# Gated sliding-window cross-attention and a top-two mixture-of-experts feed-forward layer

A Trainium2 kernel in raw Bass, and a series of changes to it. Each change is traced through the code, then its result is given.

The first block walks 64 batch rows in groups of four, computes gated windowed cross-attention, and writes the residual rows to `out` and the second normalisation to `xn_rows`. A routing block picks two experts for each token, ranks the tokens within each expert, and builds a table of row indices and probabilities for 20480 slots, 2560 per expert; an empty slot points at a zeroed trash row. The last block runs four passes of ten 512-slot tiles, two experts per pass: Pool gathers token rows by indirect DMA, PE transposes them and runs both expert layers with operands split into high and low parts, the scalar and vector engines evacuate, and Pool scatters the results into `out` with an accumulating DMA. `rows_in` and `y_sb` are double-buffered, and `h_hl` is a ring of four. Cumulative semaphores such as `xe_ps`, `ye_sb`, `g_in` and `y_out` carry the ordering between engines and DMAs within a block.

## The inputs

The reference program's inputs, by name, type and shape:

~~~text
x: float32 [64, 128, 256]
ctx_1024: float32 [64, 128, 256]
g_xattn: float32 [1]
g_ffn: float32 [1]
L0_xattn_Wq: float32 [256, 256]
L0_xattn_bq: float32 [256]
L0_xattn_Wk: float32 [256, 256]
L0_xattn_bk: float32 [256]
L0_xattn_Wv: float32 [256, 256]
L0_xattn_bv: float32 [256]
L0_xattn_Wo: float32 [256, 256]
L0_xattn_bo: float32 [256]
L0_ffn_w_g: float32 [8, 256]
L0_ffn_c_fc: float32 [8, 256, 1024]
L0_ffn_c_proj: float32 [8, 1024, 256]
~~~

## The kernel

This version passes the check below. Parts that the changes do not touch are left out, as marked.

~~~python
from contextlib import ExitStack
import concourse.bass as bass
from concourse import mybir
F32 = mybir.dt.float32
F32R = mybir.dt.float32r
F16 = mybir.dt.float16
BF16 = mybir.dt.bfloat16
I32 = mybir.dt.int32
ALU = mybir.AluOpType
ACT = mybir.ActivationFunctionType
AX = mybir.AxisListType.X
P = 128
B, S, D = 64, 128, 256
N = B * S
H, HD, W = 16, 16, 16
DC = D // P
GB = 4
GT = GB * S
NGROUP = B // GB
V4 = 4
QB = 32
KW = QB + W
SLOT = 64
KPAD = 16
KS = KPAD + S
EPS = 1e-5
E, TOPK, F = 8, 2, 1024
CAP = max(4, int(1.25 * N * TOPK / E))
NSLOT = E * CAP
ST = NSLOT // P
STE = CAP // P
MT = 512
MTE = CAP // MT
SUB = MT // P
FC = F // P
TRASH = P
SPARE = 2 * SUB
NEG = -1.0e30
C_ID, C_BAND, C_VM, C_TRI, C_ONE = 0, 128, 128 + 512, 128 + 512 + 4, 128 + 512 + 4 + 128
C_I128 = C_ONE + 128
C_I160 = C_I128 + 128
C_TOK = C_I160 + ST
C_E8 = C_TOK + TOPK * B
C_PB = C_E8 + E
C_END = C_PB + 1
def cnt(k, r, per=1):
    return k * (8 * per) + (r + 1) * per
def gcnt(k, r, per=1):
    return k * (2 * per) + (r // 4 + 1) * per
def build_kernel(nc, x, ctxT, gx, gf, wqT, bq, wkT, bk, wvT, bv, woP, bo, wgT, w1, w2, consts, out):
    ctx = ExitStack()
    with ctx:
        def sb(name, shape, dt=F32):
            return ctx.enter_context(nc.sbuf_tensor(name, shape, dt))
        def sem(name):
            return ctx.enter_context(nc.semaphore(name))
        xn_rows = nc.dram_tensor("xn_rows", [N + TRASH, D], F32, kind="Internal").ap()
        cst = sb("cst", [P, C_END])
        ident = cst[:, C_ID:C_ID + P]
        vmask = cst[:, C_VM:C_VM + V4]
        tok_id = cst[:, C_TOK:C_TOK + TOPK * B]
        e_iota = cst[:, C_E8:C_E8 + E]
        identb = sb("identb", [P, P], BF16)
        bandb = sb("bandb", [P, 512], BF16)
        gates = sb("gates", [P, 2])
        gtanh = sb("gtanh", [P, 2])
        logits = sb("logits", [P, B, E])
        att = ctx.enter_context(ExitStack())
        def sa(name, shape, dt=F32):
            return att.enter_context(nc.sbuf_tensor(name, shape, dt))
        def pa(name, shape, dt=F32):
            return att.enter_context(nc.psum_tensor(name, shape, dt))
# ... lines 73 to 140 left out
        def isint(k):
            return isinstance(k, int)
        def valid(k, r, lag):
            return not isint(k) or (8 * k + r - lag >= 0 and 8 * k + r - lag < B)
        LAGS = 3
        def schedule(eng, step):
            for r in range(4):
                step(0, r)
            with eng.Fori(0, (NGROUP - 2) // 2) as k:
                for r in range(4, 12):
                    step(k, r)
            for r in range(4, 8 + LAGS):
                step((NGROUP - 2) // 2, r)
        def has_next(k, r):
            return not isint(k) or 8 * k + r < B - 4
        block = att.enter_context(nc.Block())
        @block.sync
        def _(sp):
            sp.dma_start(cst[:, :], consts).then_inc(const_in, 16)
            sp.dma_start(gates[:, 0:1], gx.rearrange("(a n) -> a n", a=1).broadcast_to([P, 1])).then_inc(bias_in, 16)
            sp.dma_start(gates[:, 1:2], gf.rearrange("(a n) -> a n", a=1).broadcast_to([P, 1])).then_inc(bias_in, 16)
            sp.dma_start(gbo[:, :], bo.rearrange("(a n) -> a n", a=1).broadcast_to([P, D])).then_inc(bias_in, 16)
            sp.dma_start(bqk[:, 0, :], bq).then_inc(bias_in, 16)
            sp.dma_start(bqk[:, 1, :], bk).then_inc(bias_in, 16)
            sp.dma_start(bv_raw[:, :], bv.rearrange("(a n) -> a n", a=1)).then_inc(bias_in, 16)
            sp.dma_start(xg[:, 0], x_g[0]).then_inc(x_in[0], 16)
            for n, w in enumerate((wqT, wkT, wvT)):
                sp.dma_start(w_raw[:, n], w.rearrange("(c p) n -> p c n", p=P)).then_inc(weights_in, 16)
            sp.dma_start(cg[:, 0], c_g[0]).then_inc(c_in[0], 16)
            sp.dma_start(wo_sb[:, :, :], woP).then_inc(weights_in, 16)
            sp.dma_start(wg_sb[:, :, :], wgT.rearrange("(c p) e -> p c e", p=P)).then_inc(weights_in, 16)
            sp.dma_start(xg[:, 1], x_g[1]).then_inc(x_in[1], 16)
            sp.dma_start(cg[:, 1], c_g[1]).then_inc(c_in[1], 16)
            sp.wait_ge(init_pool, 1)
            sp.dma_start(xn_rows[N:N + TRASH, :], zrow[:, :]).then_inc(zero_out, 16)
            sp.dma_start(out[N:N + TRASH, :], zrow[:, :]).then_inc(zero_out, 16)
            def shift_v(k, r):
                g = (r // 4) % 2
                sp.wait_ge(v_hi, gcnt(k, r))
                sp.wait_ge(v_lo, gcnt(k, r))
                sp.dma_start(vw[QB:P, g, 0], vw[0:P - QB, g, 1]).then_inc(v_shift[g], 16)
            sp.wait_ge(init_dve, 3)
            shift_v(0, 0)
            def step(k, r):
                g = (r // 4) % 2
                if r % 4 == 0 and (not isint(k) or 8 * k + r < B - 8):
                    nxt = (2 * k + r // 4 + 2) % NGROUP
                    sp.wait_ge(xn_done, gcnt(k, r))
                    sp.wait_ge(xb_done, gcnt(k, r))
                    sp.dma_start(xg[:, g], x_g[nxt]).then_inc(x_in[g], 16)
                    sp.wait_ge(c_hi, gcnt(k, r))
                    sp.wait_ge(c_lo, gcnt(k, r))
                    sp.dma_start(cg[:, g], c_g[nxt]).then_inc(c_in[g], 16)
                if valid(k, r, 2):
                    b = r % 2
                    row = (8 * k + r - 2) * S
                    sp.wait_ge(x1_done, cnt(k, r - 2))
                    sp.dma_start(out[bass.ds(row, S), :], x1[:, b]).then_inc(x1_out[b], 16)
                    sp.wait_ge(xn2_done, cnt(k, r - 2))
                    sp.dma_start(xn_rows[bass.ds(row, S), :], xn2[:, b]).then_inc(xn2_out[b], 16)
                if r % 4 == 3 and has_next(k, r):
                    shift_v(k, r + 4)
            schedule(sp, step)
            for b in range(2):
                sp.wait_ge(x1_out[b], 16 * (B // 2))
                sp.wait_ge(xn2_out[b], 16 * (B // 2))
            sp.wait_ge(zero_out, 32)
            for g in range(2):
                sp.wait_ge(x_in[g], 16 * 8)
                sp.wait_ge(c_in[g], 16 * 8)
        @block.gpsimd
        def _(pool):
            pool.memset(zrow[:, :], 0.0).then_inc(init_pool, 1)
            pool.memset(mhalf[:, :], -0.5)
            pool.memset(eps_t[:, :], EPS)
            pool.memset(es[:, :, :, :], 0.0).then_inc(init_pool, 1)
            pool.wait_ge(init_act, 1)
            pool.wait_ge(bias_in, 16 * 6)
            pool.tensor_scalar(gbo[:, :], gbo[:, :], gtanh[:, 0:1], None, ALU.mult).then_inc(init_pool, 1)
            pool.wait_ge(init_pool, 3)
            def split_c(k, r):
                g = (r // 4) % 2
                pool.wait_ge(c_hi, gcnt(k, r))
                pool.tensor_tensor(c_hl[:, 1], cg[:, g], c_hl[:, 0].bitcast(F32), ALU.subtract).then_inc(c_lo, 1)
            def add_xb(k, r):
                g = (r // 4) % 2
                pool.wait_ge(x_in[g], 16 * (k + r // 8 + 1))
                pool.tensor_tensor(xb[:, g], xg[:, g], gbo[:, :].unsqueeze(1).to_broadcast([P, GB, D]), ALU.add).then_inc(xb_done, 1)
            def rstd_in(k, r):
                pool.wait_ge(dve_ln, gcnt(k, r, 2))
                pool.tensor_tensor(var_e[:, :], mv[:, :, 1], eps_t[:, :], ALU.add).then_inc(var_done, 1)
                pool.wait_ge(var_done, gcnt(k, r))
                pool.tensor_tensor(rstd[:, :], var_e[:, :], mhalf[:, 0:GB], ALU.pow).then_inc(rstd_done, 1)
            rstd_in(0, 0)
            split_c(0, 0)
            add_xb(0, 0)
            rstd_in(0, 4)
            def step(k, r):
                if has_next(k, r):
                    if r % 4 == 0:
                        split_c(k, r + 4)
                    if r % 4 == 2:
                        if not isint(k) or r >= 4:
                            pool.wait_ge(x1_done, cnt(k, r - 3))
                        add_xb(k, r + 4)
                if valid(k, r, 2):
                    pool.wait_ge(st2_done, cnt(k, r - 2, 2))
                    pool.tensor_tensor(var_e2[:, :], mv2[:, 1:2], eps_t[:, 0:1], ALU.add).then_inc(var2_done, 1)
                    pool.wait_ge(var2_done, cnt(k, r - 2))
                    pool.tensor_tensor(rstd2[:, :], var_e2[:, :], mhalf[:, 0:1], ALU.pow).then_inc(rstd2_done, 1)
                if r % 4 == 3 and has_next(k, r) and (not isint(k) or 8 * k + r < B - 8):
                    rstd_in(k, r + 5)
            schedule(pool, step)
        @block.scalar
        def _(act):
            act.wait_ge(bias_in, 16 * 6)
            act.activation(gtanh[:, :], gates[:, :], ACT.Tanh).then_inc(init_act, 1)
            act.wait_ge(weights_in, 16 * 5)
            act.activation(w_hl[:, :, 0], w_raw[:, :], ACT.Copy).then_inc(init_act, 1)
            act.activation(bv_hl[:, 0], bv_raw[:, :], ACT.Copy).then_inc(init_act, 1)
            def prep(k, r, part):
                g = (r // 4) % 2
                if part == 0:
                    act.wait_ge(c_in[g], 16 * (k + r // 8 + 1))
                    if not isint(k) or r >= 4:
                        act.wait_ge(v_ps, gcnt(k, r - 4))
                    act.activation(c_hl[:, 0], cg[:, g], ACT.Copy).then_inc(c_hi, 1)
                    act.wait_ge(xT_ps, gcnt(k, r))
                    act.activation(xT_hl[:, 0], ps_g[:, :, :], ACT.Copy).then_inc(xT_hi, 1)
                if part == 1:
                    act.wait_ge(q_ps, gcnt(k, r))
                    if not isint(k) or r >= 4:
                        act.wait_ge(qd_done, gcnt(k, r - 4))
                    for c in range(DC):
                        i = act.activation(q_hl[:, 0, c], ps_g[:, c], ACT.Identity, bias=bqk[:, 0, c:c + 1])
                    i.then_inc(q_hi, 1)
                if part == 2:
                    act.wait_ge(k_ps, gcnt(k, r))
                    if k_first(k, r):
                        act.wait_ge(init_dve, 3)
                    for c in range(DC):
                        i = act.activation(kT[:, g, 0, c, :, KPAD:KS], ps_g[:, c].rearrange("p (b s) -> p b s", b=GB),
                                           ACT.Identity, bias=bqk[:, 1, c:c + 1])
                    i.then_inc(k_hi, 1)
                if part == 3:
                    act.wait_ge(v_ps, gcnt(k, r))
                    act.activation(vw[:, g, 1, 0], ps_g[:, :, :].rearrange("p a (b d) -> p (a b) d", d=D), ACT.Copy).then_inc(v_hi, 1)
            def k_first(k, r):
                return isint(k) and k == 0 and r < 8
            for part in range(4):
                prep(0, 0, part)
            def step(k, r):
                if valid(k, r, 0):
                    act.wait_ge(s_sub, cnt(k, r))
                    win = es[:, r % 2, :, SLOT - KW:SLOT]
                    act.activation(win, win, ACT.Exp, scale=HD ** -0.5).then_inc(e_done, 1)
                if valid(k, r, 1):
                    act.wait_ge(pT_ps, cnt(k, r - 1))
                    act.activation(pT[:, 0], ps_p[:, :, :].rearrange("p a (b n) -> p (a b) n", n=P), ACT.Copy).then_inc(pT_hi, 1)
                if valid(k, r, 2):
                    act.wait_ge(oT_ps, cnt(k, r - 2))
                    act.activation(oT[:, :, :, :], ps_o[0:64, :].rearrange("p (q v s) -> p v q s", q=4, v=V4), ACT.Copy).then_inc(oT_done, 1)
                if valid(k, r, 3):
                    act.wait_ge(x2T_ps, cnt(k, r - 3))
                    act.activation(x2T[:, :, :], ps_m[:, D:2 * D].rearrange("p (c n) -> p c n", c=DC), ACT.Copy).then_inc(x2T_done, 1)
                if has_next(k, r):
                    prep(k, r + 4, r % 4)
            schedule(act, step)
# ... lines 309 to 385 left out
            def turn_p(k, r):
                pe.wait_ge(e_done, cnt(k, r))
                if not isint(k) or r >= 1:
                    pe.wait_ge(o_done, cnt(k, r - 1))
                for n in range(8):
                    i = pe.transpose(ps_p[:, n // 4, (n % 4) * P:(n % 4 + 1) * P],
                                     es[:, r % 2, 2 * n:2 * n + 2].rearrange("p a s -> p (a s)"), ident)
                i.then_inc(pT_ps, 1)
            def turn_o(k, r):
                o = osb[:, :, :].rearrange("p (j a h c) d -> p j a (h c d)", j=2, h=2, a=2)
                for qb in range(4):
                    i = pe.transpose(ps_o[0:64, qb * P:(qb + 1) * P], o[:, qb // 2, qb % 2], ident)
                i.then_inc(oT_ps, 1)
# ... lines 399 to 421 left out
            def project_o(k, r):
                pe.wait_ge(oT_done, cnt(k, r))
                if not isint(k) or r >= 1:
                    pe.wait_ge(x2T_done, cnt(k, r - 1))
                for v in range(V4):
                    i = pe.matmul(ps_m[:, 0:D], oT[:, v].rearrange("p q s -> p (q s)"), wo_sb[:, v], start=(v == 0), stop=(v == V4 - 1))
                i.then_inc(y_ps, 1)
            def turn_x2(k, r):
                for c in range(DC):
                    i = pe.transpose(ps_m[:, D + c * P:D + (c + 1) * P], xn2[:, r % 2, c * P:(c + 1) * P], ident)
                i.then_inc(x2T_ps, 1)
            def route(k, r):
                pe.wait_ge(x2T_done, cnt(k, r))
                if not isint(k) or r >= 1:
                    pe.wait_ge(lg_done, cnt(k, r - 1))
                for c in range(DC):
                    i = pe.matmul(ps_s[:, 0, SLOT - E:SLOT], x2T[:, c], wg_sb[:, c], start=(c == 0), stop=(c == DC - 1))
                i.then_inc(lg_ps, 1)
# ... lines 440 to 463 left out
        def _(dve):
# ... lines 465 to 470 left out
            dve.tensor_copy(identb[:, :], ident)
            dve.tensor_copy(bandb[:, :], cst[:, C_BAND:C_BAND + 512]).then_inc(init_dve, 1)
            dve.wait_ge(init_act, 3)
            dve.tensor_tensor(w_hl[:, :, 1], w_raw[:, :], w_hl[:, :, 0].bitcast(F32), ALU.subtract).then_inc(init_dve, 1)
            dve.tensor_tensor(bv_hl[:, 1], bv_raw[:, :], bv_hl[:, 0].bitcast(F32), ALU.subtract).then_inc(init_dve, 1)
            def norm_in(k, r):
                g = (r // 4) % 2
                dve.wait_ge(x_in[g], 16 * (k + r // 8 + 1))
                for b in range(GB):
                    i = dve.bn_stats(stat[:, b], xg[:, g, b])
                i.then_inc(dve_ln, 1)
            def aggregate_in(k, r):
                for b in range(GB):
                    i = dve.bn_aggr(mv[:, b], stat[:, b])
                i.then_inc(dve_ln, 1)
            def norm_out(k, r):
                g = (r // 4) % 2
                dve.wait_ge(rstd_done, gcnt(k, r))
                if not isint(k) or r >= 4:
                    dve.wait_ge(xT_ps, gcnt(k, r - 4))
                for b in range(GB):
                    i = dve.tensor_scalar(xn[:, b], xg[:, g, b], mv[:, b, 0:1], rstd[:, b:b + 1], ALU.subtract, ALU.mult)
                i.then_inc(xn_done, 1)
            def prep(k, r, part):
                g = (r // 4) % 2
                if part == 0:
                    norm_out(k, r)
                    dve.wait_ge(xT_hi, gcnt(k, r))
                    dve.tensor_tensor(xT_hl[:, 1], ps_g[:, :, :], xT_hl[:, 0].bitcast(F32), ALU.subtract).then_inc(xT_lo, 1)
                if part == 1:
                    dve.wait_ge(q_hi, gcnt(k, r))
# ... lines 502 to 517 left out
                if part == 3:
                    dve.wait_ge(v_hi, gcnt(k, r))
                    dve.tensor_tensor(vw[:, g, 1, 1], ps_g[:, :, :].rearrange("p a (b d) -> p (a b) d", d=D), vw[:, g, 1, 0],
                                      ALU.subtract).then_inc(v_lo, 1)
            norm_in(0, 0)
            dve.wait_ge(dve_ln, 1)
# ... lines 524 to 529 left out
            def soft(k, r):
# ... lines 531 to 538 left out
                dve.tensor_tensor(es[:, r % 2, :, SLOT - KW:SLOT], sc, mx[:, :].unsqueeze(2).to_broadcast([P, 16, KW]),
                                  ALU.subtract).then_inc(s_sub, 1)
            def low_p(k, r):
                dve.wait_ge(pT_hi, cnt(k, r))
                dve.tensor_tensor(pT[:, 1], ps_p[:, :, :].rearrange("p a (b n) -> p (a b) n", n=P), pT[:, 0], ALU.subtract).then_inc(pT_lo, 1)
            def take_o(k, r):
                dve.wait_ge(o_ps, cnt(k, r))
# ... lines 546 to 557 left out
            def residual(k, r):
                b, g = r % 2, (r // 4) % 2
                dve.wait_ge(y_ps, cnt(k, r))
                dve.wait_ge(xb_done, gcnt(k, r))
                if not isint(k) or r >= 2:
                    dve.wait_ge(x1_out[b], 16 * (4 * k + r // 2))
                dve.scalar_tensor_tensor(out=x1[:, b], in0=ps_m[:, 0:D], scalar=gtanh[:, 0:1], in1=xb[:, g, r % 4],
                                         op0=ALU.mult, op1=ALU.add).then_inc(x1_done, 1)
                dve.wait_ge(x1_done, cnt(k, r))
                dve.bn_stats(stat2[:, :], x1[:, b]).then_inc(st2_done, 1)
            def aggregate2(k, r):
                dve.bn_aggr(mv2[:, :], stat2[:, :]).then_inc(st2_done, 1)
            def norm2(k, r):
                b = r % 2
                dve.wait_ge(rstd2_done, cnt(k, r))
                if not isint(k) or r >= 2:
                    dve.wait_ge(xn2_out[b], 16 * (4 * k + r // 2))
                    dve.wait_ge(x2T_ps, cnt(k, r - 2))
                dve.tensor_scalar(xn2[:, b], x1[:, b], mv2[:, 0:1], rstd2[:, 0:1], ALU.subtract, ALU.mult).then_inc(xn2_done, 1)
            def keep_logits(k, r):
                dve.wait_ge(lg_ps, cnt(k, r))
                dve.tensor_copy(logits[:, bass.ds(8 * k + r, 1)].rearrange("p a e -> p (a e)"), ps_s[:, 0, SLOT - E:SLOT]).then_inc(lg_done, 1)
# ... lines 580 to 607 left out
def route_and_experts(nc, ctx, cst, gtanh, logits, xn_rows, w1, w2, out):
    def sb(name, shape, dt=F32):
        return ctx.enter_context(nc.sbuf_tensor(name, shape, dt))
    def sem(name):
        return ctx.enter_context(nc.semaphore(name))
    ident = cst[:, C_ID:C_ID + P]
    KT = TOPK * B
# ... lines 615 to 618 left out
    NPIECE = 8
    PIECE = 2 * DC * F // NPIECE
# ... lines 621 to 623 left out
    def load_weights(sp, e):
        sp.dma_start(w_raw[:, 0].rearrange("p (c f) -> p c f", c=DC), w1_e[e]).then_inc(raw_in, 16)
        sp.dma_start(w_raw[:, 1].rearrange("p (c d) -> p c d", c=FC), w2_e[e]).then_inc(raw_in, 16)
    def piece(t, n):
        return t.rearrange("p l n -> p (l n)")[:, n * PIECE:(n + 1) * PIECE]
    def split_hi(act, buf, n):
        return act.activation(piece(w_hl[:, buf, 0], n), piece(w_raw[:, :], n), ACT.Copy)
    def split_lo(eng, buf, n):
        return eng.tensor_tensor(piece(w_hl[:, buf, 1], n), piece(w_raw[:, :], n), piece(w_hl[:, buf, 0], n).bitcast(F32), ALU.subtract)
    with ExitStack() as rt:
        def sr(name, shape, dt=F32):
            return rt.enter_context(nc.sbuf_tensor(name, shape, dt))
# ... lines 636 to 651 left out
        NB = 4
        at_row = sr("at_row", [P, NB, P])
        at_col = sr("at_col", [P, NB, 2 * ST])
        ps_pre = rt.enter_context(nc.psum_tensor("ps_pre", [P, 2, 512], F32))
        ps_tot = rt.enter_context(nc.psum_tensor("ps_tot", [P, 2, 512], F32))
        ps_tab = rt.enter_context(nc.psum_tensor("ps_tab", [P, 512], F32))
# ... lines 658 to 660 left out
        def bc(ap):
            return ap.unsqueeze(2).to_broadcast([P, B, E])
        block = rt.enter_context(nc.Block())
        @block.sync
        def _(sp):
            load_weights(sp, 0)
        @block.gpsimd
        def _(pool):
            for n in range(NPIECE):
                pool.wait_ge(w_hi, n + 1)
                split_lo(pool, 0, n).then_inc(w_lo, 1)
        @block.scalar
        def _(act):
            act.wait_ge(raw_in, 32)
            for n in range(NPIECE):
                split_hi(act, 0, n).then_inc(w_hi, 1)
            act.wait_ge(dlt_done, 1)
            act.activation(ex[:, :], dlt[:, :], ACT.Exp).then_inc(exp_done, 1)
        @block.vector
        def _(dve):
            count = [0]
            def then(ins):
                count[0] += 1
                ins.then_inc(seq, 1)
                dve.wait_ge(seq, count[0])
# ... lines 686 to 688 left out
            for k in range(TOPK):
                then(dve.tensor_reduce(top[:, k], src, AX, ALU.max))
                then(dve.tensor_tensor(tmp[:, :, :], src, bc(top[:, k]), ALU.is_equal))
                then(dve.scalar_tensor_tensor(out=tmp[:, :, :], in0=tmp[:, :, :], scalar=-float(E),
                                              in1=io8[:, :].unsqueeze(1).to_broadcast([P, B, E]), op0=ALU.mult, op1=ALU.add))
                then(dve.tensor_reduce(eid[:, k], tmp[:, :, :], AX, ALU.min))
                then(dve.tensor_tensor(oh[:, k], iota, bc(eid[:, k]), ALU.is_equal))
                if k == 0:
                    then(dve.scalar_tensor_tensor(out=lg2[:, :, :], in0=oh[:, 0], scalar=-3.0e38, in1=src, op0=ALU.mult, op1=ALU.add))
                    src = lg2[:, :, :]
            dve.tensor_tensor(dlt[:, :], top[:, 1], top[:, 0], ALU.subtract).then_inc(dlt_done, 1)
            dve.wait_ge(exp_done, 1)
            then(dve.tensor_scalar(den[:, :], ex[:, :], 1.0, None, ALU.add))
            then(dve.reciprocal(inv[:, :], den[:, :]))
            then(dve.tensor_scalar(prob[:, 0], inv[:, :], gtanh[:, 1:2], None, ALU.mult))
            then(dve.tensor_tensor(prob[:, 1], prob[:, 0], ex[:, :], ALU.mult))
            dve.wait_ge(sums_ps, 1)
            then(dve.tensor_copy(tot[:, :, :].rearrange("p t e -> p (t e)"), ps_tot[:, :, :].rearrange("p a b -> p (a b)")))
            a, d = tot, 1
            n = 0
            while d < KT:
                b = sc[n % 2]
                dve.tensor_copy(b[:, 0:d], a[:, 0:d])
                then(dve.tensor_tensor(b[:, d:KT], a[:, d:KT], a[:, 0:KT - d], ALU.add))
                a, d, n = b, 2 * d, n + 1
            b = sc[n % 2]
            then(dve.tensor_tensor(b[:, :, :], a[:, :, :], tot[:, :, :], ALU.subtract))
            flat = b[:, :, :].rearrange("p t e -> p (t e)")
            then(dve.tensor_tensor(flat, ps_pre[:, :, :].rearrange("p a b -> p (a b)"), flat, ALU.add))
            then(dve.tensor_tensor(b[:, :, :], b[:, :, :], oh[:, :, :, :].rearrange("p k t e -> p (k t) e"), ALU.mult))
            then(dve.tensor_reduce(rank[:, :], b[:, :, :], AX, ALU.add))
            then(dve.tensor_scalar(valid_t[:, :], rank[:, :], float(CAP), None, ALU.is_lt))
            then(dve.scalar_tensor_tensor(out=slot_f[:, :], in0=eid[:, :, :].rearrange("p k t -> p (k t)"), scalar=float(CAP), in1=rank[:, :],
                                          op0=ALU.mult, op1=ALU.add))
            then(dve.tensor_copy(slot_i[:, :], slot_f[:, :]))
            dve.tensor_scalar(hi_i[:, :], slot_i[:, :], 7, None, ALU.arith_shift_right)
            then(dve.tensor_scalar(lo_i[:, :], slot_i[:, :], P - 1, None, ALU.bitwise_and))
            dve.tensor_copy(hi_f[:, :], hi_i[:, :])
            then(dve.tensor_copy(lo_f[:, :], lo_i[:, :]))
            then(dve.scalar_tensor_tensor(out=hi_f[:, :], in0=hi_f[:, :], scalar=1.0, in1=valid_t[:, :], op0=ALU.add, op1=ALU.mult))
            dve.tensor_scalar(hi_f[:, :], hi_f[:, :], -1.0, None, ALU.add)
            dve.tensor_tensor(tokv[:, :], cst[:, C_TOK:C_TOK + KT], lo_f[:, :], ALU.subtract)
            then(dve.tensor_tensor(pval[:, :], prob[:, :, :].rearrange("p k t -> p (k t)"), valid_t[:, :], ALU.mult))
            def hot(t, j):
                dve.tensor_scalar(at_row[:, j], cst[:, C_I128:C_I128 + P], lo_f[:, bass.ds(t, 1)], None, ALU.is_equal)
                dve.tensor_scalar(at_col[:, j, 0:ST], cst[:, C_I160:C_I160 + ST], hi_f[:, bass.ds(t, 1)], tokv[:, bass.ds(t, 1)],
                                  ALU.is_equal, ALU.mult)
                dve.tensor_scalar(at_col[:, j, ST:2 * ST], cst[:, C_I160:C_I160 + ST], hi_f[:, bass.ds(t, 1)], pval[:, bass.ds(t, 1)],
                                  ALU.is_equal, ALU.mult).then_inc(hot_done, 1)
            for j in range(NB):
                hot(j, j)
            with dve.Fori(1, KT // NB) as q:
                for j in range(NB):
                    dve.wait_ge(hot_used, NB * q - NB + j + 1)
                    hot(NB * q + j, j)
            dve.wait_ge(table_ps, 1)
            dve.tensor_copy(p_all[:, 0:ST], ps_tab[:, ST:2 * ST])
            dve.memset(p_all[:, ST:ST + SPARE], 0.0)
            dve.tensor_scalar(idx_all[:, 0:ST], ps_tab[:, 0:ST], cst[:, C_PB:C_PB + 1], None, ALU.add)
            dve.tensor_copy(idx_all[:, ST:ST + SPARE], cst[:, C_PB:C_PB + 1].to_broadcast([P, SPARE]))
        @block.tensor
        def _(pe):
            pe.wait_ge(dlt_done, 1)
            for k in range(TOPK):
                rows = oh[:, k].rearrange("p t e -> p (t e)")
                pe.matmul(ps_pre[:, k], cst[:, C_TRI:C_TRI + P], rows, start=True, stop=True)
                i = pe.matmul(ps_tot[:, k], cst[:, C_ONE:C_ONE + P], rows, start=True, stop=True)
            i.then_inc(sums_ps, 1)
            def place(n, j, first, last):
                pe.wait_ge(hot_done, n)
                return pe.matmul(ps_tab[:, 0:2 * ST], at_row[:, j], at_col[:, j], start=first, stop=last)
            for j in range(NB):
                place(j + 1, j, j == 0, False).then_inc(hot_used, 1)
            with pe.Fori(1, KT // NB - 1) as q:
                for j in range(NB):
                    place(NB * q + j + 1, j, False, False).then_inc(hot_used, 1)
            for j in range(NB):
                i = place(KT - NB + j + 1, j, False, j == NB - 1)
            i.then_inc(table_ps, 1)
    RM = 2 * MTE
    idx_st = sb("idx_st", [P, RM, SUB], I32)
    p_st = sb("p_st", [P, RM, SUB])
    rows_in = sb("rows_in", [P, 2, SUB, D])
    xT = sb("xe_T", [P, 2, 2, DC, MT], F32R)
    r_sb = sb("r_sb", [P, 2, MT])
    sq_sb = sb("sq_sb", [P, 2, MT])
    HR = 4
    h_hl = sb("h_hl", [P, HR, 2, MT], F32R)
    y_sb = sb("y_sb", [P, 2, SUB, D])
    ps_x = ctx.enter_context(nc.psum_tensor("pe_x", [P, DC, 512], F32))
    ps_h = ctx.enter_context(nc.psum_tensor("pe_h", [P, 2, 512], F32))
    ps_y = ctx.enter_context(nc.psum_tensor("pe_y", [P, SUB, 512], F32))
    gate_t = sb("gate_t", [P, 1])
    staged, gate_done = sem("staged"), sem("gate_done")
    g_in = [sem(f"g_in{i}") for i in range(2)]
    xe_ps, xe_hi, xe_lo = sem("xe_ps"), sem("xe_hi"), sem("xe_lo")
    h_ps, relu_done, sq_done, h_hi, h_lo, g2_done = sem("h_ps"), sem("relu_done"), sem("sq_done"), sem("h_hi"), sem("h_lo"), sem("g2_done")
    ye_ps, ye_sb, y_out = sem("ye_ps"), sem("ye_sb"), sem("y_out")
    def mc(k, r):
        return k * RM + (r + 1)
    def nch(k, r, f):
        return k * (RM * FC) + (r * FC + f + 1)
    def later(k, r, n):
        return k, r + n
    block = ctx.enter_context(nc.Block())
    @block.sync
    def _(sp):
        with sp.Fori(0, E // 2) as k:
            for h in range(2):
                sp.wait_ge(w_hi, (2 * k + h + 1) * NPIECE)
                sp.wait_ge(w_lo, (2 * k + h + 1) * NPIECE)
                load_weights(sp, (2 * k + h + 1) % E)
        sp.wait_ge(raw_in, 32 * (E + 1))
    @block.gpsimd
    def _(pool):
        def gate(k, r, n):
            if not (isinstance(k, int) and r == 0 and n == 0):
                pool.wait_ge(gate_done, k * (5 * RM) + 5 * r + n)
            pool.tensor_tensor(gate_t[:, :], ident[:, 0:1], ident[:, 0:1], ALU.add).then_inc(gate_done, 1)
        def gather(k, r, first=False):
            b = r % 2
            pool.wait_ge(staged, mc(k, r))
            if not first:
                pool.wait_ge(xe_ps, mc(k, r) - 2)
                gate(k, r - 1, 0)
            for s in range(SUB):
                pool.indirect_dma_start(rows_in[:, b, s], None, xn_rows,
                                        bass.IndirectOffsetOnAxis(ap=idx_st[:, r % RM, s:s + 1], axis=0)).then_inc(g_in[b], 16)
        def scatter(k, r):
            for s in range(SUB):
                pool.wait_ge(ye_sb, 4 * mc(k, r) - 3 + s)
                pool.wait_ge(y_out, 64 * mc(k, r) - 64 + 16 * s)
                gate(k, r, s + 1)
                pool.indirect_dma_start(out, bass.IndirectOffsetOnAxis(ap=idx_st[:, r % RM, s:s + 1], axis=0),
                                        y_sb[:, r % 2, s], None, compute_op=ALU.add).then_inc(y_out, 16)
        gather(0, 0, True)
        with pool.Fori(0, E // 2) as k:
            for r in range(RM):
                gather(k, r + 1)
                if r % MTE in (1, 2):
                    for n in range(4):
                        m = (r % MTE - 1) * 4 + n
                        pool.wait_ge(w_hi, (2 * k + r // MTE + 1) * NPIECE + m + 1)
                        split_lo(pool, 1 - r // MTE, m).then_inc(w_lo, 1)
                scatter(k, r)
        pool.wait_ge(y_out, 16 * ST)
        pool.wait_ge(g_in[0], 64 * (NSLOT // MT // 2 + 1))
        pool.wait_ge(g_in[1], 64 * (NSLOT // MT // 2))
    @block.scalar
    def _(act):
        def x_hi(k, r):
            act.wait_ge(xe_ps, mc(k, r))
            act.activation(xT[:, r % 2, 0], ps_x[:, :, :], ACT.Copy).then_inc(xe_hi, 1)
        def evac(k, r):
            for s in range(SUB):
                if s < SUB - 1:
                    act.wait_ge(ye_ps, (SUB - 1) * (mc(k, r) - 1) + s + 1)
                else:
                    act.wait_ge(g2_done, nch(k, r, FC - 1))
                act.activation(y_sb[:, r % 2, s], ps_y[:, s, 0:D], ACT.Copy, scale=p_st[:, r, s:s + 1]).then_inc(ye_sb, 1)
        x_hi(0, 0)
        with act.Fori(0, E // 2) as k:
            for r in range(RM):
                for f in range(FC):
                    n = r * FC + f
                    if f == 2 and r > 0:
                        if r > 1:
                            act.wait_ge(y_out, 64 * mc(k, r - 3))
                        else:
                            act.wait_ge(y_out, 64 * RM * k)
                        evac(k, r - 1)
                    act.wait_ge(h_ps, nch(k, r, f))
                    if n >= 2:
                        act.wait_ge(sq_done, nch(k, r, f) - 2)
                    act.activation(r_sb[:, f % 2], ps_h[:, f % 2], ACT.Relu).then_inc(relu_done, 1)
                    act.wait_ge(relu_done, nch(k, r, f))
                    if n >= HR:
                        act.wait_ge(g2_done, nch(k, r, f) - HR)
                    act.activation(h_hl[:, f % HR, 0], r_sb[:, f % 2], ACT.Square).then_inc(h_hi, 1)
                    if f == 5:
                        x_hi(k, r + 1)
                    if r % MTE == 1:
                        if f == 0:
                            act.wait_ge(raw_in, 32 * (2 * k + r // MTE + 2))
                        split_hi(act, 1 - r // MTE, f).then_inc(w_hi, 1)
            act.wait_ge(y_out, 64 * mc(k, RM - 3))
            evac(k, RM - 1)
    @block.tensor
    def _(pe):
        def turn(k, r):
            b = r % 2
            pe.wait_ge(g_in[b], 64 * (MTE * k + r // 2 + 1))
            if not (isinstance(k, int) and r == 0):
                pe.wait_ge(xe_lo, mc(k, r) - 1)
            for c in range(DC):
                for s in range(SUB):
                    i = pe.transpose(ps_x[:, c, s * P:(s + 1) * P], rows_in[:, b, s, c * P:(c + 1) * P], ident)
            i.then_inc(xe_ps, 1)
        def first_layer(k, r, f):
            e = r // MTE
            if f == 0:
                pe.wait_ge(xe_hi, mc(k, r))
                pe.wait_ge(xe_lo, mc(k, r))
                if r % MTE == 0:
                    pe.wait_ge(w_hi, (2 * k + e + 1) * NPIECE)
                    pe.wait_ge(w_lo, (2 * k + e + 1) * NPIECE)
            if r * FC + f >= 2:
                pe.wait_ge(relu_done, nch(k, r, f) - 2)
            n = 0
            for c in range(DC):
                for w, a in ((0, 0), (0, 1), (1, 0)):
                    i = pe.matmul(ps_h[:, f % 2], w_hl[:, e, w, 0, c * F + f * P:c * F + (f + 1) * P], xT[:, r % 2, a, c],
                                  start=(n == 0), stop=(n == 3 * DC - 1))
                    n += 1
            i.then_inc(h_ps, 1)
        def second_layer(k, r, f):
            e = r // MTE
            pe.wait_ge(h_hi, nch(k, r, f))
            pe.wait_ge(h_lo, nch(k, r, f))
            for s in range(SUB):
                if f == 0 and r > 0:
                    pe.wait_ge(ye_sb, 4 * mc(k, r - 1) - 3 + s)
                if f == 0 and r == 0 and s == 0:
                    pe.wait_ge(ye_sb, 4 * RM * k)
                for a, w in ((0, 0), (0, 1), (1, 0)):
                    i = pe.matmul(ps_y[:, s, 0:D], h_hl[:, f % HR, a, s * P:(s + 1) * P], w_hl[:, e, w, 1, f * D:(f + 1) * D],
                                  start=(f == 0 and a == 0 and w == 0), stop=(f == FC - 1 and a == 1))
                if f == FC - 1 and s < SUB - 1:
                    i.then_inc(ye_ps, 1)
            i.then_inc(g2_done, 1)
        LAG = 2
        turn(0, 0)
        with pe.Fori(0, E // 2) as k:
            for r in range(RM):
                for f in range(FC):
                    first_layer(k, r, f)
                    if f == 4:
                        turn(k, r + 1)
                    n = r * FC + f - LAG
                    if n >= 0:
                        second_layer(k, n // FC, n % FC)
            for n in range(RM * FC - LAG, RM * FC):
                second_layer(k, n // FC, n % FC)
    @block.vector
    def _(dve):
        def stage(k, r):
            dve.tensor_copy(p_st[:, r % RM], p_all[:, bass.ds((k * RM + r) * SUB, SUB)])
            dve.tensor_copy(idx_st[:, r % RM], idx_all[:, bass.ds((k * RM + r) * SUB, SUB)]).then_inc(staged, 1)
        def x_lo(k, r):
            dve.wait_ge(xe_hi, mc(k, r))
            dve.tensor_tensor(xT[:, r % 2, 1], ps_x[:, :, :], xT[:, r % 2, 0].bitcast(F32), ALU.subtract).then_inc(xe_lo, 1)
        stage(0, 0)
        stage(0, 1)
        x_lo(0, 0)
        with dve.Fori(0, E // 2) as k:
            for r in range(RM):
                for f in range(FC):
                    n = r * FC + f
                    dve.wait_ge(relu_done, nch(k, r, f))
                    dve.tensor_tensor(sq_sb[:, f % 2], r_sb[:, f % 2], r_sb[:, f % 2], ALU.mult).then_inc(sq_done, 1)
                    dve.wait_ge(sq_done, nch(k, r, f))
                    dve.wait_ge(h_hi, nch(k, r, f))
                    dve.tensor_tensor(h_hl[:, f % HR, 1], sq_sb[:, f % 2], h_hl[:, f % HR, 0].bitcast(F32), ALU.subtract).then_inc(h_lo, 1)
                    if f == 3:
                        stage(k, r + 2)
                    if f == 5:
                        x_lo(k, r + 1)
def pack_constants():
    import numpy as np
    c = np.zeros((P, C_END), np.float32)
    p = np.arange(P)
    c[:, C_ID:C_ID + P] = np.eye(P)
    q = p % QB
    for half_block in range(8):
        par, j = half_block // 4, half_block % 2
        qb = 2 * j + par
        k = np.arange(KW)
        ok = (k[None] >= q[:, None] + 1) & (k[None] <= q[:, None] + W)
        if qb == 0:
            ok &= (k[None] - q[:, None] - 1) <= q[:, None]
        c[:, C_BAND + half_block * SLOT:C_BAND + half_block * SLOT + KW] = np.where(ok, 0.0, NEG)
    c[:, C_VM:C_VM + V4] = ((p[:, None] % 64) // 16) == np.arange(V4)[None]
    c[:, C_TRI:C_TRI + P] = p[:, None] < p[None]
    c[:, C_ONE:C_ONE + P] = 1.0
    c[:, C_I128:C_I128 + P] = p[None]
    c[:, C_I160:C_I160 + ST] = np.arange(ST)[None]
    c[:, C_TOK:C_TOK + TOPK * B] = (np.arange(TOPK * B)[None] % B) * S + p[:, None] - N
    c[:, C_E8:C_E8 + E] = np.arange(E)[None]
    c[:, C_PB] = p + N
    return c
def kernel(x, ctx_1024, g_xattn, g_ffn, L0_xattn_Wq, L0_xattn_bq, L0_xattn_Wk, L0_xattn_bk, L0_xattn_Wv, L0_xattn_bv,
           L0_xattn_Wo, L0_xattn_bo, L0_ffn_w_g, L0_ffn_c_fc, L0_ffn_c_proj):
    import numpy as np
    import concourse.bacc as bacc
    from concourse.bass_utils import run_bass_kernel_spmd
    def lay(a, *steps):
        a = np.asarray(a)
        for kind, how in steps:
            a = a.reshape(how) if kind == "reshape" else a.transpose(how)
        return np.ascontiguousarray(a)
    arrays = {
        "x": lay(x, ("reshape", (N, D))),
        "ctxT": lay(ctx_1024, ("reshape", (N, D)), ("turn", (1, 0))),
        "gx": lay(g_xattn),
        "gf": lay(g_ffn),
        "wqT": lay(L0_xattn_Wq, ("turn", (1, 0))),
        "bq": lay(L0_xattn_bq, ("reshape", (DC, P)), ("turn", (1, 0))),
        "wkT": lay(L0_xattn_Wk, ("turn", (1, 0))),
        "bk": lay(L0_xattn_bk, ("reshape", (DC, P)), ("turn", (1, 0))),
        "wvT": lay(L0_xattn_Wv, ("turn", (1, 0))),
        "bv": lay(L0_xattn_bv),
        "woP": lay(L0_xattn_Wo, ("turn", (1, 0)), ("reshape", (DC, 2, V4, HD, D)), ("turn", (1, 0, 3, 2, 4)), ("reshape", (64, V4, D))),
        "bo": lay(L0_xattn_bo),
        "wgT": lay(L0_ffn_w_g, ("turn", (1, 0))),
        "w1": lay(L0_ffn_c_fc),
        "w2": lay(L0_ffn_c_proj),
        "consts": pack_constants(),
    }
    nc = bacc.Bacc("TRN2", target_bir_lowering=False, num_devices=1)
    args = [nc.dram_tensor(f"in_{n}", a.shape, mybir.dt.from_np(a.dtype), kind="ExternalInput").ap() for n, a in arrays.items()]
    args.append(nc.dram_tensor("out_rows", (N + TRASH, D), F32, kind="ExternalOutput").ap())
    build_kernel(nc, *args)
    r = run_bass_kernel_spmd(nc, [{f"in_{n}": a for n, a in arrays.items()}], core_ids=[0])
    return r.results[0]["out_rows"][:N].reshape(B, S, D)
~~~

## The check

Each version is built for the chip and then run in the instruction-level simulator with its race detector on. The run must end, and the outputs must be finite and agree with the reference within bounds. A version can fail by a data race (a PSUM bank conflict among them), a semaphore race, a deadlock, NaN or inf, wrong values, a read of memory that it has not written, or a refusal by the build. The simulator fills memory that was never written with NaN and refuses most reads of bytes that still belong to an earlier tile.

## Change 1, to the kernel above

~~~diff
--- before.py
+++ after.py
@@ -778,18 +778,18 @@
     ps_x = ctx.enter_context(nc.psum_tensor("pe_x", [P, DC, 512], F32))
     ps_h = ctx.enter_context(nc.psum_tensor("pe_h", [P, 2, 512], F32))
     ps_y = ctx.enter_context(nc.psum_tensor("pe_y", [P, SUB, 512], F32))
-    gate_t = sb("gate_t", [P, 1])
+    gate_t = sb("gate_t", [P, 3])
     staged, gate_done = sem("staged"), sem("gate_done")
     g_in = [sem(f"g_in{i}") for i in range(2)]
     xe_ps, xe_hi, xe_lo = sem("xe_ps"), sem("xe_hi"), sem("xe_lo")
     h_ps, relu_done, sq_done, h_hi, h_lo, g2_done = sem("h_ps"), sem("relu_done"), sem("sq_done"), sem("h_hi"), sem("h_lo"), sem("g2_done")
     ye_ps, ye_sb, y_out = sem("ye_ps"), sem("ye_sb"), sem("y_out")
+    X0 = 1
+    GATES = 5 * RM + 1
     def mc(k, r):
         return k * RM + (r + 1)
     def nch(k, r, f):
         return k * (RM * FC) + (r * FC + f + 1)
-    def later(k, r, n):
-        return k, r + n
     block = ctx.enter_context(nc.Block())
     @block.sync
     def _(sp):
@@ -802,25 +802,26 @@
     @block.gpsimd
     def _(pool):
         def gate(k, r, n):
-            if not (isinstance(k, int) and r == 0 and n == 0):
-                pool.wait_ge(gate_done, k * (5 * RM) + 5 * r + n)
-            pool.tensor_tensor(gate_t[:, :], ident[:, 0:1], ident[:, 0:1], ALU.add).then_inc(gate_done, 1)
+            pool.wait_ge(gate_done, k * GATES + (5 * r + n + 1))
+            pool.tensor_tensor(gate_t[:, 0:1], ident[:, 0:1], ident[:, 0:1], ALU.add).then_inc(gate_done, 1)
         def gather(k, r, first=False):
             b = r % 2
             pool.wait_ge(staged, mc(k, r))
             if not first:
-                pool.wait_ge(xe_ps, mc(k, r) - 2)
+                pool.wait_ge(xe_ps, X0 + mc(k, r) - 2)
                 gate(k, r - 1, 0)
             for s in range(SUB):
                 pool.indirect_dma_start(rows_in[:, b, s], None, xn_rows,
                                         bass.IndirectOffsetOnAxis(ap=idx_st[:, r % RM, s:s + 1], axis=0)).then_inc(g_in[b], 16)
         def scatter(k, r):
             for s in range(SUB):
-                pool.wait_ge(ye_sb, 4 * mc(k, r) - 3 + s)
-                pool.wait_ge(y_out, 64 * mc(k, r) - 64 + 16 * s)
+                pool.wait_ge(ye_sb, X0 + 4 * mc(k, r) - 3 + s)
+                if r > 0 or s > 0:
+                    pool.wait_ge(y_out, 64 * mc(k, r) - 64 + 16 * s)
                 gate(k, r, s + 1)
                 pool.indirect_dma_start(out, bass.IndirectOffsetOnAxis(ap=idx_st[:, r % RM, s:s + 1], axis=0),
                                         y_sb[:, r % 2, s], None, compute_op=ALU.add).then_inc(y_out, 16)
+        pool.tensor_tensor(gate_t[:, 0:1], ident[:, 0:1], ident[:, 0:1], ALU.add).then_inc(gate_done, 1)
         gather(0, 0, True)
         with pool.Fori(0, E // 2) as k:
             for r in range(RM):
@@ -831,13 +832,15 @@
                         pool.wait_ge(w_hi, (2 * k + r // MTE + 1) * NPIECE + m + 1)
                         split_lo(pool, 1 - r // MTE, m).then_inc(w_lo, 1)
                 scatter(k, r)
+            pool.wait_ge(y_out, 64 * mc(k, RM - 1))
+            gate(k, RM, 0)
         pool.wait_ge(y_out, 16 * ST)
         pool.wait_ge(g_in[0], 64 * (NSLOT // MT // 2 + 1))
         pool.wait_ge(g_in[1], 64 * (NSLOT // MT // 2))
     @block.scalar
     def _(act):
         def x_hi(k, r):
-            act.wait_ge(xe_ps, mc(k, r))
+            act.wait_ge(xe_ps, X0 + mc(k, r))
             act.activation(xT[:, r % 2, 0], ps_x[:, :, :], ACT.Copy).then_inc(xe_hi, 1)
         def evac(k, r):
             for s in range(SUB):
@@ -846,6 +849,7 @@
                 else:
                     act.wait_ge(g2_done, nch(k, r, FC - 1))
                 act.activation(y_sb[:, r % 2, s], ps_y[:, s, 0:D], ACT.Copy, scale=p_st[:, r, s:s + 1]).then_inc(ye_sb, 1)
+        act.activation(gate_t[:, 2:3], ident[:, 0:1], ACT.Copy).then_inc(ye_sb, X0)
         x_hi(0, 0)
         with act.Fori(0, E // 2) as k:
             for r in range(RM):
@@ -855,7 +859,7 @@
                         if r > 1:
                             act.wait_ge(y_out, 64 * mc(k, r - 3))
                         else:
-                            act.wait_ge(y_out, 64 * RM * k)
+                            act.wait_ge(gate_done, X0 + k * GATES)
                         evac(k, r - 1)
                     act.wait_ge(h_ps, nch(k, r, f))
                     if n >= 2:
@@ -907,9 +911,9 @@
             pe.wait_ge(h_lo, nch(k, r, f))
             for s in range(SUB):
                 if f == 0 and r > 0:
-                    pe.wait_ge(ye_sb, 4 * mc(k, r - 1) - 3 + s)
+                    pe.wait_ge(ye_sb, X0 + 4 * mc(k, r - 1) - 3 + s)
                 if f == 0 and r == 0 and s == 0:
-                    pe.wait_ge(ye_sb, 4 * RM * k)
+                    pe.wait_ge(ye_sb, X0 + k * (4 * RM))
                 for a, w in ((0, 0), (0, 1), (1, 0)):
                     i = pe.matmul(ps_y[:, s, 0:D], h_hl[:, f % HR, a, s * P:(s + 1) * P], w_hl[:, e, w, 1, f * D:(f + 1) * D],
                                   start=(f == 0 and a == 0 and w == 0), stop=(f == FC - 1 and a == 1))
@@ -917,6 +921,7 @@
                     i.then_inc(ye_ps, 1)
             i.then_inc(g2_done, 1)
         LAG = 2
+        pe.transpose(ps_h[:, 0, 0:P], ident, ident).then_inc(xe_ps, X0)
         turn(0, 0)
         with pe.Fori(0, E // 2) as k:
             for r in range(RM):
~~~

The change offsets `xe_ps`, `ye_sb` and `gate_done` by one early increment each, closes every pass with a `y_out` wait and an extra gate, and makes `evac(k, 0)` wait on `gate_done`. Two things are to be checked: whether `gate_done` reaches `X0 + k * GATES` only after all earlier passes' scatters have landed, and whether every wait on `xe_ps` and `ye_sb` counts the added increment.

Pool's first instruction raises `gate_done` to 1. Each pass then runs 10 gather gates, 40 scatter gates and the closing `gate(k, RM, 0)`, which makes `GATES` = 51, and every gate waits for the count its predecessor left. So 1 + 51k is produced by the closing gate of pass k - 1. That gate stands behind a `y_out` wait of 640k, 40 DMAs times 16 for each of k passes, and no later scatter has been issued, so all of them have landed. The same wait covers r = 0, s = 0, where `scatter` skips its own.

With the early transpose counted, `turn(k, r)` leaves `xe_ps` at 1 + mc(k, r). `x_hi` waits for exactly that, and `gather` for two less, which is the previous reader of its `rows_in` half. Copy s of `evac(k, r)` leaves `ye_sb` at 1 + 4 * mc(k, r) - 3 + s, the value in `scatter` and `second_layer`; at r = 0 the wait 1 + 40k names the last copy of the previous pass. The scratch writes of Pool and the scalar engine use separate columns of `gate_t`, so they do not meet; the early transpose writes `ps_h[:, 0, 0:P]`, which PE itself later overwrites, in program order, with a matmul that has `start` set.

Verdict: it passes the check.

Result: the version passed the check.

## Change 2, on top of change 1

~~~diff
--- before.py
+++ after.py
@@ -816,8 +816,8 @@
         def scatter(k, r):
             for s in range(SUB):
                 pool.wait_ge(ye_sb, X0 + 4 * mc(k, r) - 3 + s)
-                if r > 0 or s > 0:
-                    pool.wait_ge(y_out, 64 * mc(k, r) - 64 + 16 * s)
+                if r % MTE == 0 and r > 0 and s == 0:
+                    pool.wait_ge(y_out, 64 * mc(k, r - 1))
                 gate(k, r, s + 1)
                 pool.indirect_dma_start(out, bass.IndirectOffsetOnAxis(ap=idx_st[:, r % RM, s:s + 1], axis=0),
                                         y_sb[:, r % 2, s], None, compute_op=ALU.add).then_inc(y_out, 16)
~~~

The change removes the `y_out` wait before each scatter DMA, keeping one only where a pass's second expert begins. Two things are to be checked: whether scatter DMAs that may now be in flight together never accumulate into the same row of `out`, trash rows included, and whether `y_out` at `64 * mc(k, r - 3)` still proves that tile's scatters have finished reading `y_sb`.

`idx_all[:, 0:ST]` is `ps_tab` plus the one column `C_PB`, which holds `p + N`. An empty slot has 0 in `ps_tab`, so in every column it names row N + p. At most 16384 of the 20480 slots are filled, so some expert has at least 512 empty ones. Slots follow rank, so these include the whole last tile of that expert, r % MTE = 4, and its four DMAs all name rows N to N + 127.

For that tile the new condition is false at every s. The `ye_sb` wait covers `evac` but not this tile's DMA s = 0, and `gate` is a Pool add, so DMA s = 1 starts while s = 0 may be unfinished. The DMA page of the Trainium skill says an accumulate reads its destination and writes later with nothing holding the bytes. The two race on `out`. On a chip only additions of zero to rows dropped by `[:N]` could be lost; the detector still counts the race.

`y_sb` holds: `evac(k, r - 1)` follows `turn(k, r)`, whose full `g_in` count covers gathers queued behind `scatter(k, r - 3)`, and their completion on each engine means its earlier reads are done.

Verdict: it fails with a data race.

Result: the version failed with a data race.

~~~text
RaceCondition: Single-core race (core 0)
READ(out_rows) without proper synchronization with prior op WRITE(out_rows) that updates y_out to 272, but this READ only waited on y_out >= 256. Both are SDMA packets (numbered per (queue, engine) ring, over the whole run, in the order their producers registered them): prior is packet #40 on SWDGE queue 0 (qPoolDynamic) engine 0; current is packet #41 on SWDGE queue 0 (qPoolDynamic) engine 0: same ring (engine 0), but no packet from #40 up to (not including) #41 carries DMB, and a bit on the later packet itself orders nothing before it. Remedy: DMB on the earlier packet (or one between them)  [cut]
[cut]
~~~

## Change 3, on top of change 1

~~~diff
--- before.py
+++ after.py
@@ -33,7 +33,7 @@
 MTE = CAP // MT
 SUB = MT // P
 FC = F // P
-TRASH = P
+TRASH = CAP
 SPARE = 2 * SUB
 NEG = -1.0e30
 C_ID, C_BAND, C_VM, C_TRI, C_ONE = 0, 128, 128 + 512, 128 + 512 + 4, 128 + 512 + 4 + 128
@@ -42,7 +42,7 @@
 C_TOK = C_I160 + ST
 C_E8 = C_TOK + TOPK * B
 C_PB = C_E8 + E
-C_END = C_PB + 1
+C_END = C_PB + ST + SPARE
 def cnt(k, r, per=1):
     return k * (8 * per) + (r + 1) * per
 def gcnt(k, r, per=1):
@@ -172,8 +172,9 @@
             sp.dma_start(xg[:, 1], x_g[1]).then_inc(x_in[1], 16)
             sp.dma_start(cg[:, 1], c_g[1]).then_inc(c_in[1], 16)
             sp.wait_ge(init_pool, 1)
-            sp.dma_start(xn_rows[N:N + TRASH, :], zrow[:, :]).then_inc(zero_out, 16)
-            sp.dma_start(out[N:N + TRASH, :], zrow[:, :]).then_inc(zero_out, 16)
+            for rows in (xn_rows, out):
+                sp.dma_start(rows[N:N + TRASH, :].rearrange("(t p) d -> p t d", p=P),
+                             zrow[:, :].unsqueeze(1).to_broadcast([P, STE, D])).then_inc(zero_out, 16)
             def shift_v(k, r):
                 g = (r // 4) % 2
                 sp.wait_ge(v_hi, gcnt(k, r))
@@ -727,7 +728,7 @@
             then(dve.tensor_copy(lo_f[:, :], lo_i[:, :]))
             then(dve.scalar_tensor_tensor(out=hi_f[:, :], in0=hi_f[:, :], scalar=1.0, in1=valid_t[:, :], op0=ALU.add, op1=ALU.mult))
             dve.tensor_scalar(hi_f[:, :], hi_f[:, :], -1.0, None, ALU.add)
-            dve.tensor_tensor(tokv[:, :], cst[:, C_TOK:C_TOK + KT], lo_f[:, :], ALU.subtract)
+            dve.tensor_tensor(tokv[:, :], cst[:, C_TOK:C_TOK + KT], rank[:, :], ALU.subtract)
             then(dve.tensor_tensor(pval[:, :], prob[:, :, :].rearrange("p k t -> p (k t)"), valid_t[:, :], ALU.mult))
             def hot(t, j):
                 dve.tensor_scalar(at_row[:, j], cst[:, C_I128:C_I128 + P], lo_f[:, bass.ds(t, 1)], None, ALU.is_equal)
@@ -744,8 +745,8 @@
             dve.wait_ge(table_ps, 1)
             dve.tensor_copy(p_all[:, 0:ST], ps_tab[:, ST:2 * ST])
             dve.memset(p_all[:, ST:ST + SPARE], 0.0)
-            dve.tensor_scalar(idx_all[:, 0:ST], ps_tab[:, 0:ST], cst[:, C_PB:C_PB + 1], None, ALU.add)
-            dve.tensor_copy(idx_all[:, ST:ST + SPARE], cst[:, C_PB:C_PB + 1].to_broadcast([P, SPARE]))
+            dve.tensor_tensor(idx_all[:, 0:ST], ps_tab[:, 0:ST], cst[:, C_PB:C_PB + ST], ALU.add)
+            dve.tensor_copy(idx_all[:, ST:ST + SPARE], cst[:, C_PB + ST:C_PB + ST + SPARE])
         @block.tensor
         def _(pe):
             pe.wait_ge(dlt_done, 1)
@@ -809,23 +810,24 @@
             pool.wait_ge(staged, mc(k, r))
             if not first:
                 pool.wait_ge(xe_ps, X0 + mc(k, r) - 2)
-                gate(k, r - 1, 0)
+                gate(k, r - 2, 0)
             for s in range(SUB):
                 pool.indirect_dma_start(rows_in[:, b, s], None, xn_rows,
                                         bass.IndirectOffsetOnAxis(ap=idx_st[:, r % RM, s:s + 1], axis=0)).then_inc(g_in[b], 16)
         def scatter(k, r):
             for s in range(SUB):
                 pool.wait_ge(ye_sb, X0 + 4 * mc(k, r) - 3 + s)
-                if r > 0 or s > 0:
-                    pool.wait_ge(y_out, 64 * mc(k, r) - 64 + 16 * s)
+                if r % MTE == 0 and r > 0 and s == 0:
+                    pool.wait_ge(y_out, 64 * mc(k, r - 1))
                 gate(k, r, s + 1)
                 pool.indirect_dma_start(out, bass.IndirectOffsetOnAxis(ap=idx_st[:, r % RM, s:s + 1], axis=0),
                                         y_sb[:, r % 2, s], None, compute_op=ALU.add).then_inc(y_out, 16)
         pool.tensor_tensor(gate_t[:, 0:1], ident[:, 0:1], ident[:, 0:1], ALU.add).then_inc(gate_done, 1)
         gather(0, 0, True)
+        gather(0, 1, True)
         with pool.Fori(0, E // 2) as k:
             for r in range(RM):
-                gather(k, r + 1)
+                gather(k, r + 2)
                 if r % MTE in (1, 2):
                     for n in range(4):
                         m = (r % MTE - 1) * 4 + n
@@ -836,7 +838,7 @@
             gate(k, RM, 0)
         pool.wait_ge(y_out, 16 * ST)
         pool.wait_ge(g_in[0], 64 * (NSLOT // MT // 2 + 1))
-        pool.wait_ge(g_in[1], 64 * (NSLOT // MT // 2))
+        pool.wait_ge(g_in[1], 64 * (NSLOT // MT // 2 + 1))
     @block.scalar
     def _(act):
         def x_hi(k, r):
@@ -979,7 +981,7 @@
     c[:, C_I160:C_I160 + ST] = np.arange(ST)[None]
     c[:, C_TOK:C_TOK + TOPK * B] = (np.arange(TOPK * B)[None] % B) * S + p[:, None] - N
     c[:, C_E8:C_E8 + E] = np.arange(E)[None]
-    c[:, C_PB] = p + N
+    c[:, C_PB:C_END] = N + (np.arange(ST + SPARE)[None] % STE) * P + p[:, None]
     return c
 def kernel(x, ctx_1024, g_xattn, g_ffn, L0_xattn_Wq, L0_xattn_bq, L0_xattn_Wk, L0_xattn_bk, L0_xattn_Wv, L0_xattn_bv,
            L0_xattn_Wo, L0_xattn_bo, L0_ffn_w_g, L0_ffn_c_fc, L0_ffn_c_proj):
~~~

The change gives each slot of an expert its own trash row, issues gathers two tiles ahead, and lets one expert's scatters overlap. Two things are to be checked: whether `y_out` at `64 * mc(k, r - 3)` proves that tile's scatters have finished reading `y_sb` before `evac` rewrites it, and whether `tokv` less `rank` plus the `C_PB` columns gives the right row in `idx_all`.

Tile r - 3's scatters bring `y_out` to 64 * mc(k, r - 3), but one expert's scatters now overlap, so tile r - 2's increments could fill that sum early. A second order closes this. `gather(k, r)` is issued after `scatter(k, r - 3)` on the same Pool queue, and `turn(k, r)` waits for its full `g_in` count from all 16 engines. The DMA page of the Trainium skill states that when a later descriptor of an engine's queue completes, earlier ones have finished reading. `evac(k, r - 1)` waits for `second_layer(k, r - 1, FC - 1)`, which PE issues after `turn(k, r)`. `evac(k, 0)` waits for the closing gate.

A kept token leaves tok - N - rank at partition rank % 128, column 20e + rank // 128. `C_PB` there holds N + rank, so the sum is tok. An empty slot names N plus its position in the expert, 0 to 2559, inside `TRASH` = 2560. A token's two experts differ, so one expert's 20 DMAs name distinct rows. Full-count waits at r = 5 and at the pass end separate experts.

Verdict: it passes the check.

Result: the version passed the check.

## Change 4, on top of change 3

~~~diff
--- before.py
+++ after.py
@@ -817,8 +817,8 @@
         def scatter(k, r):
             for s in range(SUB):
                 pool.wait_ge(ye_sb, X0 + 4 * mc(k, r) - 3 + s)
-                if r % MTE == 0 and r > 0 and s == 0:
-                    pool.wait_ge(y_out, 64 * mc(k, r - 1))
+                if r > 0 or s > 0:
+                    pool.wait_ge(y_out, 64 * mc(k, r) - 64 + 16 * s)
                 gate(k, r, s + 1)
                 pool.indirect_dma_start(out, bass.IndirectOffsetOnAxis(ap=idx_st[:, r % RM, s:s + 1], axis=0),
                                         y_sb[:, r % 2, s], None, compute_op=ALU.add).then_inc(y_out, 16)
~~~

The change makes each scatter DMA wait again on `y_out` for the one before it, keeping per-slot trash rows and gathers two tiles ahead. Two things are to be checked: whether the `y_out` waits and the pass-end gate leave at most one scatter DMA in flight, and whether `gather(k, r + 2)` refills `rows_in` only after `turn(k, r)` has read it.

Before DMA s, `scatter(k, r)` waits for `y_out` at 640k + 64r + 16s, which is 16 for every scatter DMA ahead of it. Only r = 0, s = 0 has no wait of its own: in pass 0 nothing precedes it, and later the `y_out` wait that closed the previous pass already demanded 640k. No scatter DMA leaves before that count is full, so no later one can lend increments, and at most one scatter is in flight. Accumulates therefore never meet, and `y_out` at 64 * mc(k, r - 3) means that tile has left `y_sb`.

`gather(k, r + 2)` writes `rows_in[:, r % 2]`, last read by `turn(k, r)`. Its wait is `X0` + mc(k, r + 2) - 2 = 1 + mc(k, r). The early transpose supplies 1 and each `turn` one more, on its last transpose, and matmuls complete in program order, so the reader has finished.

The index it needs comes from `stage(k, r + 2)`, behind `relu_done` of tile r, which needs no scatter later than tile r - 2, and Pool issues those before this gather, so no circle forms. Tiles 0 to 41 give 21 per half, matching both final `g_in` waits.

Verdict: it passes the check.

Result: the version passed the check.

## Change 5, on top of change 1

~~~diff
--- before.py
+++ after.py
@@ -849,7 +849,7 @@
                 else:
                     act.wait_ge(g2_done, nch(k, r, FC - 1))
                 act.activation(y_sb[:, r % 2, s], ps_y[:, s, 0:D], ACT.Copy, scale=p_st[:, r, s:s + 1]).then_inc(ye_sb, 1)
-        act.activation(gate_t[:, 2:3], ident[:, 0:1], ACT.Copy).then_inc(ye_sb, X0)
+        act.activation(y_sb[:, 0, 0, 0:1], ident[:, 0:1], ACT.Copy).then_inc(ye_sb, X0)
         x_hi(0, 0)
         with act.Fori(0, E // 2) as k:
             for r in range(RM):
~~~

The change points the scalar engine's initial one-column copy, which raises `ye_sb` by `X0`, at `y_sb[:, 0, 0, 0:1]` instead of `gate_t[:, 2:3]`. Two things are to be checked: whether that write is ordered before `evac(0, 0)` writes the same bytes, and whether the first `ye_sb` wait in `scatter(0, 0)` can pass only after `evac` has filled `y_sb[:, 0, 0]`.

`ye_sb` is raised only by the scalar engine: once by the copy into `y_sb[:, 0, 0, 0:1]`, then once by each of the four activations of an `evac`. `second_layer(0, 0, 0)` at s = 0 waits for `X0` + 0 = 1, which is that copy complete. `evac(0, 0)` at s = 0 waits for `ye_ps` at 3 * 0 + 0 + 1 = 1, raised by `second_layer(0, 0, FC - 1)`. PE issues that behind `second_layer(0, 0, 0)`, and matmuls complete in program order. The path from copy to `ye_sb`, to PE, to `ye_ps`, to `evac` orders the two writes by semaphores.

`scatter(0, 0)` at s = 0 waits for `X0` + 4 * 1 - 3 + 0 = 2. The copy leaves 1, and the second increment comes with the s = 0 activation, which rewrites all 256 columns of `y_sb[:, 0, 0]`. The DMA therefore never reads the copied identity value.

The copy stands before `act.Fori`, so it runs once, and it still adds `X0`, so every other `ye_sb` count is unchanged. In `gate_t` only Pool's column 0 remains in use.

Verdict: it passes the check.

Result: the version passed the check.
